# A change to a kernel

A Trainium2 kernel in raw Bass. Each change is traced through the code before it is run; then its result is given, and at the end why.

## The inputs

From the reference program:

~~~python
kernel_name = 'mk_adaln_d2_jaxref_r8_daa2c0'
~~~

The reference program's inputs, by name, type and shape:

~~~text
L0_attn_hidden_states: float32 [8, 512, 256]
L0_attn_w_qkv: float32 [256, 384]
L0_attn_k_pos: float32 [8, 16, 8]
L0_attn_v_pos: float32 [8, 16, 8]
L0_attn_k_cw1: float32 [128, 128]
L0_attn_k_cb1: float32 [128]
L0_attn_k_cw2: float32 [128, 8]
L0_attn_k_cb2: float32 [8]
L0_attn_v_cw1: float32 [128, 128]
L0_attn_v_cb1: float32 [128]
L0_attn_v_cw2: float32 [128, 8]
L0_attn_v_cb2: float32 [8]
L0_attn_mem_ck: float32 [8, 1, 8]
L0_attn_mem_cv: float32 [8, 1, 8]
L0_attn_w_gate: float32 [256, 96]
L0_attn_b_gate: float32 [96]
L0_attn_w_out: float32 [256, 256]
L0_ffn_gate_weight: float32 [32, 128, 256]
L0_ffn_up_weight: float32 [32, 128, 256]
L0_ffn_down_weight: float32 [32, 256, 128]
L0_ffn_topk_idx: int32 [2048, 4]
L0_ffn_topk_weight: float32 [2048, 4]
L0_c: float32 [8, 256]
L0_wmod: float32 [256, 1536]
L1_attn_c_attn_w: float32 [256, 768]
L1_attn_c_attn_b: float32 [768]
L1_attn_c_proj_w: float32 [256, 256]
L1_attn_c_proj_b: float32 [256]
L1_attn_cam_gate: float32 [128]
L1_attn_cam_w0: float32 [1]
L1_attn_cam_w1: float32 [1]
L1_ffn_ln_w: float32 [256]
L1_ffn_ff_ln_w: float32 [256]
L1_ffn_wq: float32 [256, 2048]
L1_ffn_wk: float32 [256, 512]
L1_ffn_wv: float32 [256, 512]
L1_ffn_wo: float32 [2048, 256]
L1_ffn_wg: float32 [256, 16]
L1_ffn_w1: float32 [16, 256, 256]
L1_ffn_w3: float32 [16, 256, 256]
L1_ffn_w2: float32 [16, 256, 256]
L1_c: float32 [8, 256]
L1_wmod: float32 [256, 1536]
~~~

## The kernel

This version passes the check below. Parts that the changes do not touch are left out, as marked.

~~~python
import math
from contextlib import ExitStack
import numpy as np
import concourse.bass as bass
from concourse import mybir
F32 = mybir.dt.float32
BF16 = mybir.dt.bfloat16
U32 = mybir.dt.uint32
I32 = mybir.dt.int32
ALU = mybir.AluOpType
ACT = mybir.ActivationFunctionType
AX = mybir.AxisListType.X
# ... lines 13 to 20 left out
        self.sem, self.n, self.total, self.values = sem, 0, 0, {}
    def tick(self, by=1):
        self.n += by
        return by
    def mark(self, step, by=1):
        self.n += by
        self.values[step] = self.n
        return by
    def at(self, step):
        return self.values[step] if step in self.values else 1
# ... lines 31 to 35 left out
    def take(self, signal, step):
        i = self.k % len(self.banks)
        self.k += 1
        old, self.held[i] = self.held[i], (signal, step)
        self.bank[step] = self.banks[i]
        return self.banks[i], old
    def of(self, step):
        return self.bank[step]
# ... lines 44 to 46 left out
    def wait_ge(self, sem, value):
        return self
    def then_inc(self, sem, by):
        return self
# ... lines 51 to 58 left out
def vacate(e, old):
    if old:
        e.wait_ge(old[0].sem, old[0].at(old[1]))
# ... lines 62 to 136 left out
def program(nc, D, out):
    with ExitStack() as top:
        def sem(n):
            return top.enter_context(nc.semaphore(n))
        def sig(n):
            return Signal(sem(n))
        def sbt(ctx, n, shape, dt=F32):
            return ctx.enter_context(nc.sbuf_tensor(n, shape, dt))
        engines = (nc.tensor, nc.vector, nc.scalar, nc.gpsimd, nc.sync)
        PS = top.enter_context(nc.psum_tensor("PS", [128, 8, 512], F32))
        ident = sbt(top, "ident", [128, 128])
        ones = sbt(top, "ones", [128, 128])
        mb2 = sbt(top, "mb", [128, 2, 3, 256])
# ... lines 150 to 153 left out
        xout = out.rearrange("b (i p) d -> p (b i) d", p=128)
# ... lines 155 to 169 left out
        def load_mod(e, sig_, slot, step, layer, half, b):
            e.dma_start(mb2[:, slot, :, :].rearrange("p c d -> p (c d)"),
                        D["modr"][b:b + 1, layer, 768 * half:768 * half + 768].to_broadcast([128, 768])
                        ).then_inc(sig_.sem, sig_.mark(step, 16))
# ... lines 174 to 176 left out
        def dve_moments(e, dve, b, X):
            for i in range(4):
                chain(e, dve)
                e.bn_stats(st6[:, i, :], X(4 * b + i)).then_inc(dve.sem, dve.tick())
                chain(e, dve)
                e.bn_aggr(mv[:, i, :], st6[:, i, :]).then_inc(dve.sem, dve.tick())
            chain(e, dve)
            e.tensor_scalar(rs[:, 0, :], mv[:, :, 1], EPS, None, ALU.add).then_inc(dve.sem, dve.mark(("var", b)))
        def dve_normalise(e, act, dve, b, X, dst, mb, rows=(0, 1, 2, 3)):
            if 0 in rows:
                e.wait_ge(act.sem, act.at(("root", b)))
# ... lines 188 to 194 left out
                                       ).then_inc(dve.sem, dve.mark(("norm", b)))
        def act_root(e, act, dve, b, kind="root", var="var"):
# ... lines 197 to 207 left out
            e.wait_ge(act.sem, act.at((name + "root", b)))
# ... lines 209 to 235 left out
        def phase_a(ctx, slots, owner):
            def sb(n, shape, dt=F32):
                return sbt(ctx, "a_" + n, shape, dt)
            wq = sb("wq", [128, 2, 704])
# ... lines 240 to 268 left out
            Xa = sb("X", [128, 12, 256])
            h = sb("h", [128, 4, 256])
            hT = sb("hT", [128, 2, 512])
# ... lines 272 to 297 left out
            acc = sb("acc", [128, 2, 4, 256])
# ... lines 299 to 305 left out
            to = sb("to", [128, 128])
            oT = sb("oT", [128, 2, 128])
            tmp = sb("tmp", [128, 256])
            c_b, c_b2 = sig("a_rows"), sig("a_rowmod")
            pe, dve, act, c_in = sig("a_tensor"), sig("a_vector"), sig("a_scalar"), sig("a_inputs")
            c_s, c_kv, c_kr, c_out = sig("a_split"), sig("a_kv"), sig("a_kr"), sig("a_out")
            c_t, c_l, c_p, pool_ = sig("a_tokens"), sig("a_lists"), sig("a_project"), sig("a_pool")
            c_c, c_id, c_ch, c_z, c_m = sig("a_cond"), sig("a_ident"), sig("a_choices"), sig("a_zeros"), sig("a_modr")
            c_w = [sig(f"a_wmod{i}") for i in range(2)]
# ... lines 315 to 317 left out
            hot = acc[:, 1, :, :].rearrange("p i d -> p (i d)").bitcast(BF16).rearrange("p (c e) -> p c e", c=64)
# ... lines 319 to 329 left out
            onesb = small[:, 1104:1168].bitcast(BF16)
# ... lines 331 to 336 stand in the diff
            c_max = [sig(f"a_max{i}") for i in range(2)]
# ... lines 338 to 340 left out
            def X(g):
# ... lines 342 to 354 left out
            def chained(n):
                _, b, i, hf, kind, _, _, _ = quads[n]
# ... lines 357 to 372 left out
            def steps(prepare, compressed, probe, shift, moved, score, times, fold, turn, project, close, after):
# ... lines 374 to 390 left out
                for s in range(quads[-1][0] + 5):
# ... lines 392 to 404 left out
                        first += 1
# ... lines 406 to 412 stand in the diff
                    order = [(k / parts, side.piece) for k in range(parts)]
# ... lines 414 to 429 left out
            def idle(*a):
                return iter(())
            def sync(e):
                def load_x(b):
                    if b >= 3:
                        e.wait_ge(c_out.sem, c_out.at(("x", b - 3)))
                    e.dma_start(Xa[:, 4 * (b % 3):4 * (b % 3) + 4, :], xin[:, 4 * b:4 * b + 4, :]
# ... lines 437 to 443 stand in the diff
                    yield
                    yield
                    e.wait_ge(c_kv.sem, c_kv.at(("kv", b)))
# ... lines 447 to 465 left out
                    for j, s in enumerate((0, 1, 0, 2, 0, 1)):
                        for z in range(2):
                            e.dma_start(K6[8 * j:8 * j + 8, y, z, :, :],
                                        D["scr"][s, 0:64, 2, :].rearrange("(c d) t -> d c t", d=8)
                                        ).then_inc(c_k6[y].sem, c_k6[y].mark(("k6", b), 16))
                    for _ in range(6):
# ... lines 472 to 477 stand in the diff
                        e.wait_ge(c_m.sem, c_m.at(("md", 1)))
                    e.wait_ge(c_s.sem, c_s.at(("s", b)))
# ... lines 480 to 493 left out
                def moved(b, i):
                    e.wait_ge(act.sem, act.at(("shT", b, i)))
                    for kind in range(2):
                        for s in range(3):
                            row = (80, 96)[kind] + s
                            e.dma_start(Q6[row:row + 1, :, 128 * i:128 * i + 128],
                                        shT[32 * s:32 * s + 32, i % 2, kind, :]
                                        ).then_inc(c_max[i % 2].sem, c_max[i % 2].mark(("max", 4 * b + i), 16))
                def close(b):
                    e.wait_ge(dve.sem, dve.at(("x", b, 3)))
# ... lines 504 to 510 stand in the diff
                    if k == 0:
                        e.wait_ge(dve.sem, dve.at(("norm", b + 2)))
                        e.dma_start(mb2[:, b % 2, 0:2, :].rearrange("p c d -> p (c d)"),
                                    D["modr"][b:b + 1, 0, 768:1280].to_broadcast([128, 512])
                                    ).then_inc(c_b2.sem, c_b2.mark(("rows", b), 16))
                    elif k == 7:
                        e.wait_ge(dve.sem, dve.at(("norm", 8 + b)))
                        e.dma_start(D["brow"][512 * b:512 * b + 512, :].rearrange("(i p) d -> p i d", p=128),
                                    Xa[:, 4 * (b % 3):4 * (b % 3) + 4, :]).then_inc(c_b.sem, c_b.mark(("rows", b), 16))
                    elif k == 8 and b < 4:
                        e.wait_ge(c_b.sem, c_b.at(("rows", b)))
# ... lines 522 to 528 left out
                    e.dma_start(t[:], D[n]).then_inc(c_p.sem, c_p.mark("project", 16))
# ... lines 530 to 541 left out
                                ).then_inc(c_in.sem, c_in.mark("all", 16))
# ... lines 543 to 550 left out
            def tensor(e):
                def prepare(b):
                    def project(c0, n, free, step):
                        p, old = RM.take(*free)
                        vacate(e, old)
# ... lines 556 to 563 stand in the diff
                    e.wait_ge(dve.sem, dve.at(("hT", b, 0)))
                    e.wait_ge(act.sem, act.at(("hT", b, 1)))
                    if b == 0:
                        e.wait_ge(c_p.sem, c_p.at("project"))
# ... lines 568 to 585 left out
                        e.wait_ge(c_in.sem, c_in.at("all"))
# ... lines 587 to 701 left out
                                     start=False, stop=True).then_inc(pe.sem, pe.mark(("top", b, u, kind, gs[0])))
# ... lines 703 to 711 left out
                             ).then_inc(pe.sem, pe.mark(("top", b, u, kind, gs[0])))
# ... lines 713 to 774 left out
                    e.wait_ge(dve.sem, dve.at(("acc", 4 * (4 * b + i) + 3)))
# ... lines 776 to 778 left out
                def project(b, i):
                    p, old = RP.take(dve, ("y", b, i))
                    vacate(e, old)
                    e.wait_ge(act.sem, act.at(("oT", b, i)))
                    for k in range(2):
                        e.matmul(p[:, 0:256], oT[:, k, :], wo[:, k, :], start=(k == 0), stop=(k == 1)
                                 ).then_inc(pe.sem, pe.mark(("y", b, i)))
# ... lines 786 to 814 left out
                e.wait_ge(c_id.sem, c_id.at("ident"))
                steps(prepare, compressed, probe, idle, moved, score, times, fold, turn, project, idle, idle)
# ... lines 817 to 825 stand in the diff
                    yield
# ... lines 827 to 847 left out
                        e.wait_ge(c_in.sem, c_in.at("all"))
# ... lines 849 to 919 left out
                            ).then_inc(c_ch.sem, c_ch.mark("all", 16))
# ... lines 921 to 929 left out
            def vector(e):
# ... lines 931 to 941 left out
                def split3_bits(dst, src, rest, step):
# ... lines 943 to 950 left out
                    e.tensor_tensor(rest, rest, dst[1], ALU.subtract).then_inc(dve.sem, dve.tick())
# ... lines 952 to 970 stand in the diff
                        dve_normalise(e, act, dve, b, X, h, mb, (k,))
                        if k < 3:
# ... lines 973 to 979 stand in the diff
                        starts()
# ... lines 981 to 986 left out
                        e.wait_ge(c_p.sem, c_p.at("project"))
# ... lines 988 to 1023 left out
                        e.wait_ge(c_in.sem, c_in.at("all"))
# ... lines 1025 to 1059 left out
                def compressed(b, i):
# ... lines 1061 to 1067 left out
                    e.tensor_reduce(z4[:, 0, :], cs[:], AX, ALU.max).then_inc(dve.sem, dve.mark(("top", b, i)))
# ... lines 1069 to 1124 left out
                    e.tensor_tensor(ac.rearrange("p (a d) -> p a d", d=8), ac.rearrange("p (a d) -> p a d", d=8),
# ... lines 1126 to 1131 stand in the diff
                    n = (96 if i else 128) if kind else 128 * i + 128
                    c = 4 * hh + gs[0]
                    e.wait_ge(pe.sem, pe.at(("top", b, u, kind, gs[0])))
# ... lines 1135 to 1137 left out
                                    ).then_inc(dve.sem, dve.mark(("top", b, u, kind, gs[0])))
# ... lines 1139 to 1143 left out
                def fold(n):
                    _, b, i, hf, kind, _, _, _ = quads[n]
# ... lines 1146 to 1159 left out
                    e.tensor_tensor(av, av, tv, ALU.add).then_inc(dve.sem, dve.mark(("acc", c)))
                def after(b, k):
# ... lines 1162 to 1176 left out
                    elif 3 <= k < 7:
                        if k == 3:
                            e.wait_ge(c_out.sem, c_out.at(("x", b)))
                            e.wait_ge(c_b2.sem, c_b2.at(("rows", b)))
# ... lines 1181 to 1186 stand in the diff
                def choices():
                    e.wait_ge(c_ch.sem, c_ch.at("all"))
# ... lines 1189 to 1192 left out
                                    ).then_inc(dve.sem, dve.mark("hot"))
# ... lines 1194 to 1293 left out
            def pool(e):
                e.memset(v9[:], 1.0).then_inc(pool_.sem, pool_.tick())
                chain(e, pool_)
                e.memset(qsp[64:128, :, 2, :], 0.0).then_inc(pool_.sem, pool_.mark("zero"))
                e.dma_start(tok[:], D["tok"]).then_inc(c_t.sem, c_t.mark("tok", 16))
# ... lines 1299 to 1305 stand in the diff
                    yield
                    e.wait_ge(dve.sem, dve.at(("top", b, i)))
# ... lines 1308 to 1315 left out
                def times(n):
                    if n == 0:
                        e.wait_ge(dve.sem, dve.at("slots"))
                    if n % 3 == 0 and n < 192:
                        c = n // 3
                        e.wait_ge(act.sem, act.at(("exp", 3 * c, 3)))
                        e.indirect_dma_start(D["list"], bass.IndirectOffsetOnAxis(slots[:, c:c + 1], 0),
# ... lines 1323 to 1329 stand in the diff
                return sbt(ctx, "bc_" + n, shape, dt)
            T = 48
            lnw, wk, wv, wq, y0, h0, hT0, W = first
            order = (4, 5, 6, 7, 0, 1, 2, 3)
            Xs = sb("X", [128, 32, 256])
# ... lines 1335 to 1338 left out
            ids = sb("ids", [128, T, 2], U32)
# ... lines 1340 to 1350 left out
            mc = sb("mod", [128, 3, 3, 256])
            h = sb("h", [128, 4, 256])
            hT = sb("hT", [128, 2, 512])
# ... lines 1354 to 1380 left out
            def steps(front, main, tile, begin):
                for _ in front(0):
                    pass
                ahead, mains, t = iter(()), [], 0
                for s in range(94):
                    if s % 10 == 0 and s < 80:
                        mains.append(main(s // 10))
                    if s % 10 == 4 and s < 70:
                        ahead = front(s // 10 + 1)
                    if s >= 66:
                        begin(s - 77)
                    next(ahead, None)
                    for pieces in (mains[-3:-1], mains[-1:]):
                        if t < T + 2:
                            tile(t)
                            t += 1
                        for m in pieces:
                            next(m, None)
            def idle(*a):
                return iter(())
            def sync(e):
                def mod(n):
                    e.dma_start(mc[:, n % 3, :, :].rearrange("p c d -> p (c d)"),
                                D["modr"][order[n]:order[n] + 1, 1, 0:768].to_broadcast([128, 768])
                                ).then_inc(c_mc[n % 3].sem, c_mc[n % 3].mark(n, 16))
                def rows(b):
                    e.dma_start(Xs[:, 4 * b:4 * b + 4, :], xout[:, 4 * b:4 * b + 4, :]
                                ).then_inc(c_x[b].sem, c_x[b].mark("x", 16))
# ... lines 1409 to 1424 left out
                def begin(k):
# ... lines 1426 to 1430 left out
                    elif k == -1:
                        for w, n in ((wk, "wk1"), (wq, "wq1"), (wv, "wv1")):
                            e.dma_start(w[:], D[n]).then_inc(c_fw.sem, c_fw.tick(16))
# ... lines 1434 to 1448 stand in the diff
                e.dma_start(ba[:], D["ba1"]).then_inc(c_in.sem, c_in.tick(16))
                e.dma_start(bv[:], D["bv1"].to_broadcast([128, 256])).then_inc(c_in.sem, c_in.tick(16))
                e.dma_start(lw[:, 0:1], D["cw0"]).then_inc(c_in.sem, c_in.tick(16))
                e.dma_start(lw[:, 1:2], D["cw1c"]).then_inc(c_in.sem, c_in.tick(16))
# ... lines 1453 to 1467 stand in the diff
                for t in range(T):
# ... lines 1469 to 1484 left out
                                                 ).then_inc(c_y[b].sem, c_y[b].mark("rows", 16))
# ... lines 1486 to 1489 left out
                        e.wait_ge(c_in.sem, c_in.at("all"))
                    pe_columns(e, pe, dve, act, R, "hT", (dve, ("norm", n)), h, n)
                    yield
                    e.wait_ge(dve.sem, dve.at(("hT", n, 0)))
                    e.wait_ge(act.sem, act.at(("hT", n, 1)))
# ... lines 1495 to 1648 left out
                        e.wait_ge(dve.sem, dve.at(("top", n, kind, i)))
# ... lines 1650 to 1688 left out
                            e.wait_ge(c_w.sem, c_w.at("all"))
                        e.wait_ge(c_x[b].sem, c_x[b].at("x"))
                        e.wait_ge(c_y[b].sem, c_y[b].at("rows"))
# ... lines 1692 to 1720 left out
                        e.wait_ge(pe.sem, pe.at(("hT", n - 1, 1)))
# ... lines 1722 to 1730 left out
                        e.wait_ge(c_in.sem, c_in.at("all"))
# ... lines 1732 to 1805 left out
                                        ).then_inc(dve.sem, dve.mark(("top", n, kind, i)))
# ... lines 1807 to 1844 left out
                            e.wait_ge(act.sem, act.at(("hroot", 99)))
# ... lines 1846 to 1876 left out
        def phase_d(ctx, slots, owner, tally, ti, tt, first):
# ... lines 1878 to 1889 left out
            HT = sb("HT", [128, 2, 512])
# ... lines 1891 to 1900 left out
            lg = sb("lg", [128, 4, 16])
            top = sb("top", [128, 4, 8])
# ... lines 1903 to 1921 left out
            c_in, c_b, c_n, c_x, c_o = sig("d_inputs"), sig("d_table"), sig("d_new"), sig("d_x"), sig("d_out")
            c_mb = [sig(f"d_mod{i}") for i in range(2)]
            c_q = [sig(f"d_q{i}") for i in range(4)]
            c_k = [sig(f"d_k{i}") for i in range(2)]
            c_p = [sig(f"d_pairs{i}") for i in range(2)]
            S = Ring([PS[:, 0:2, :], PS[:, 2:4, :]])
            TX = Ring([PS[:, 4, :], PS[:, 5, :], PS[:, 6, :], PS[:, 7, :]])
# ... lines 1929 to 1942 left out
            projects = []
# ... lines 1944 to 1964 stand in the diff
                for m in sorted(ahead):
# ... lines 1966 to 1979 stand in the diff
                    if n >= 5 and n % 2 and (n - 5) // 2 < 4 * N:
                        turn((n - 5) // 2, 0)
                    if n < 8 * N:
# ... lines 1983 to 1988 stand in the diff
                        if 0 <= b < 8 and n - 64 * (b + 1) in late:
                            after(*late[n - 64 * (b + 1)], b)
                    if n < 7 * N and n % N in ahead:
                        before(*ahead[n % N], n // N + 1)
            def idle(*a):
                return iter(())
            def sync(e):
                def before(piece, k, b):
# ... lines 1997 to 2000 left out
                        e.wait_ge(dve.sem, dve.at(("lg", b - 2)))
# ... lines 2002 to 2013 left out
                def after(piece, k, b):
# ... lines 2015 to 2017 left out
                    elif piece == "x2":
                        if b < 7:
                            e.wait_ge(dve.sem, dve.at(("norm", b + 1)))
# ... lines 2021 to 2023 left out
                        if b == 7:
# ... lines 2025 to 2028 left out
                            e.dma_start(tab, D["tiles"]).then_inc(c_b.sem, c_b.mark("table", 16))
                            e.dma_start(lte, D["lte"]).then_inc(c_b.sem, c_b.mark("table", 16))
# ... lines 2031 to 2038 stand in the diff
                        for s in range(2):
                            if kind == "q":
                                r, sem_ = 64 * (g % 2) + 32 * s, c_q[a % 2 * 2 + c]
# ... lines 2042 to 2052 stand in the diff
                    for k in range(2):
                        p, old = TX.take(act, (name, b, k))
# ... lines 2055 to 2059 left out
                def before(piece, k, b):
                    if piece == "hT" and b:
                        columns("hT", h, ("h", b), b)
                def after(piece, k, b):
# ... lines 2064 to 2068 left out
                        e.wait_ge(act.sem, act.at(("HT", b)))
# ... lines 2070 to 2072 left out
                                         start=(k == 0), stop=(k == 1)).then_inc(pe.sem, pe.mark(("lg", b)))
                    elif piece == "rank":
                        p, old = TX.take(dve, ("rank", b))
                        vacate(e, old)
                        e.wait_ge(dve.sem, dve.at(("hot", b)))
                        e.matmul(p[:, 0:64], below[:], hot[:].rearrange("p i e -> p (i e)"), start=True, stop=False)
                        for i in range(1, 4):
                            for j in range(i):
                                e.matmul(p[:, 16 * i:16 * i + 16], onesb[:], hot[:, j, :], start=False,
                                         stop=(i == 3 and j == 2))
# ... lines 2083 to 2106 stand in the diff
                    p, old = S.take(act, ("exp", n))
# ... lines 2108 to 2113 left out
                    for r in range(2):
                        rows = slice(64 * r, 64 * r + 64)
# ... lines 2116 to 2157 left out
                        e.wait_ge(c_in.sem, c_in.at("all"))
# ... lines 2159 to 2166 left out
            def scalar(e):
                def before(piece, k, b):
# ... lines 2169 to 2176 left out
                            e.wait_ge(pe.sem, pe.at(("hT", b, k)))
                            e.activation(hT2[:, b % 2, k, :], TX.of(("hT", b, k)), ACT.Copy
                                         ).then_inc(act.sem, act.mark(("hT", b, k)))
                        act.mark(("hT", b), 0)
                def after(piece, k, b):
                    if piece == "h2root":
                        act_root(e, act, dve, b, "h2root", "h2var")
                    elif piece == "HT":
                        for k in range(2):
                            e.wait_ge(pe.sem, pe.at(("HT", b, k)))
                            e.activation(HT[:, k, :], TX.of(("HT", b, k)), ACT.Copy
                                         ).then_inc(act.sem, act.mark(("HT", b, k)))
                        act.mark(("HT", b), 0)
# ... lines 2190 to 2201 stand in the diff
                    nk = 128 * i + 128
# ... lines 2203 to 2224 left out
            def vector(e):
                def moments(row, i):
                    chain(e, dve)
                    e.bn_stats(st6[:, i, :], row).then_inc(dve.sem, dve.tick())
                    chain(e, dve)
                    e.bn_aggr(mv[:, i, :], st6[:, i, :]).then_inc(dve.sem, dve.tick())
# ... lines 2231 to 2241 left out
                        e.wait_ge(act.sem, act.at((name + "root", b)))
# ... lines 2243 to 2262 left out
                            e.wait_ge(c_mb[b % 2].sem, c_mb[b % 2].at(("mod", b)))
# ... lines 2264 to 2272 left out
                                e.wait_ge(pe.sem, pe.at(("HT", b - 2)))
# ... lines 2274 to 2283 left out
                            e.wait_ge(pe.sem, pe.at(("hT", b + 1)))
# ... lines 2285 to 2294 left out
                        e.tensor_tensor(xb[:], xb[:], y, ALU.add).then_inc(dve.sem, dve.mark(("xa", b)))
                    elif piece == "lg":
                        e.wait_ge(pe.sem, pe.at(("lg", b)))
                        e.tensor_copy(lg[:].rearrange("p i e -> p (i e)"), TX.of(("lg", b))[:, 0:64]
                                      ).then_inc(dve.sem, dve.mark(("lg", b)))
# ... lines 2300 to 2307 left out
                                        ).then_inc(dve.sem, dve.mark(("ge", b)))
# ... lines 2309 to 2317 left out
                                        ).then_inc(dve.sem, dve.mark(("hot", b)))
                    elif piece == "rank":
                        p = TX.of(("rank", b))
                        e.wait_ge(pe.sem, pe.at(("rank", b)))
# ... lines 2322 to 2326 left out
                                        ).then_inc(dve.sem, dve.mark(("rank", b)))
                    elif piece == "gates":
                        e.wait_ge(act.sem, act.at(("ge", b)))
# ... lines 2330 to 2357 left out
                def table():
# ... lines 2359 to 2386 left out
                    e.tensor_tensor(tt[:, 1, :], tl[:, 0, :], tl[:, 2, :], ALU.subtract).then_inc(dve.sem, dve.tick())
# ... lines 2388 to 2405 stand in the diff
                    nk = 128 * i + 128
                    if n == 0:
                        e.wait_ge(c_in.sem, c_in.at("all"))
# ... lines 2409 to 2430 left out
                def collect(J):
                    b, _, i, _, _ = unit(4 * J)
# ... lines 2433 to 2438 left out
            def pool(e):
                def after(piece, j, b):
                    if piece == "meta":
                        if j == 0:
                            e.wait_ge(dve.sem, dve.at(("pos", b)))
                            e.wait_ge(c_n.sem, c_n.at("new"))
                        for m in (2 * j, 2 * j + 1):
# ... lines 2446 to 2453 stand in the diff
                        kind_, a_, c_ = previous[key]
                        sem_ = c_q[a_ % 2 * 2 + c_] if kind_ == "q" else c_k[c_]
                        e.wait_ge(sem_.sem, sem_.at(previous[key]))
                    e.wait_ge(dve.sem, dve.at(key))
                    e.tensor_tensor(rr[:, 0, :], tr_[:, 0, 0, :], tr_[:, 1, 1, :], ALU.subtract
                                    ).then_inc(pool_.sem, pool_.tick())
                    e.tensor_tensor(rr[:, 1, :], tr_[:, 0, 1, :], tr_[:, 1, 0, :], ALU.add
                                    ).then_inc(pool_.sem, pool_.mark(key))
                def scores(n):
                    if n:
# ... lines 2464 to 2477 stand in the diff
                                    zr[:, n % 7, :].unsqueeze(2).to_broadcast([128, 2, nk]), ALU.mult
                                    ).then_inc(pool_.sem, pool_.mark(("p", n)))
                steps(idle, after, project, scores, idle, idle, idle, idle, idle)
            return ((tensor, vector, scalar, pool, sync),
                    (pe, dve, act, pool_, c_in, c_r, c_wo, c_b, c_n, c_x, c_o, *c_mb, *c_q, *c_k, *c_p), (S, TX))
        def phase_e(ctx, ti, tt, W):
            def sb(n, shape, dt=F32):
                return sbt(ctx, "e_" + n, shape, dt)
            T = 72
            Xs = sb("X", [128, 32, 256])
            place = sb("place", [128, 1])
            kept = sb("kept", [128, 144])
            to = sb("to", [128, 8, 2], U32)
# ... lines 2491 to 2516 left out
                def rows(t):
                    if t >= 4:
                        e.wait_ge(pe.sem, pe.at(("xT", t - 4)))
                        e.wait_ge(dve.sem, dve.at(("gates", t - 4)))
                    for a in range(2):
                        k = 2 * t + a
                        row = e.value_load(ti[0:1, 0, k:k + 1], min_val=0, max_val=17 * 4096 - 128)
                        e.dma_start(xg[:, t % 4, a, :], D["xrow"][bass.ds(row, 128), :]
                                    ).then_inc(c_g[t % 4].sem, c_g[t % 4].mark(("rows", t), 16))
# ... lines 2526 to 2529 left out
                                ).then_inc(c_gb.sem, c_gb.mark("all", 16))
# ... lines 2531 to 2562 left out
                    e.wait_ge(c_g[t % 4].sem, c_g[t % 4].at(("rows", t)))
# ... lines 2564 to 2709 left out
        W = sbt(top, "W", [128, 24576])
# ... lines 2711 to 2782 left out
def kernel(**inputs):
# ... lines 2784 to 2787 left out
    for name, a in layouts({k: np.asarray(v) for k, v in inputs.items()}).items():
        arrays["in_" + name] = a
        aps[name] = nc.dram_tensor("in_" + name, a.shape, mybir.dt.from_np(a.dtype), kind="ExternalInput").ap()
    aps["kvs"] = nc.dram_tensor("kvs", (128, 512), F32, kind="Internal").ap()
    aps["list"] = nc.dram_tensor("list", (96 * 128, 1), U32, kind="Internal").ap()
    aps["brow"] = nc.dram_tensor("brow", (2048, 256), F32, kind="Internal").ap()
    aps["yrow"] = nc.dram_tensor("yrow", (96 * 128, 256), F32, kind="Internal").ap()
    aps["scr"] = nc.dram_tensor("scr", (3, 128, 3, 512), BF16, kind="Internal").ap()
    aps["xrow"] = nc.dram_tensor("xrow", (17 * 4096, 265), F32, kind="Internal").ap()
# ... lines 2797 to 2803 left out
~~~

## The check

Each version is built for the chip and then run in the instruction-level simulator with its race detector on. The run must end, and the outputs must be finite and agree with the reference within bounds. A version can fail by a data race, a semaphore race, a deadlock, NaN or inf, wrong values, a read of memory that it has not written, or a refusal by the build. The simulator fills memory that was never written with NaN and refuses most reads of bytes that still belong to an earlier tile. The race detector takes semaphore waits and drains, with what follows from them, as order. Queue order serves between TensorE's matmuls and transposes, except in the row-tile case below; on another engine it does not order a compute instruction's write after an earlier compute instruction's read, whatever the distance. It also counts as data races, when nothing orders them, two engines on one PSUM bank and 32-partition quadrant, reads included; two matmuls from different row tiles of one tiling mode into one bank and quadrant; and two Pool instructions in which different Q7 cores both read or both write the same 16 partitions, the cores being counted from each operand's start partition. A wait on an engine's compute instruction covers its earlier compute instructions. Most reads of SBUF or PSUM bytes last written under another tensor's name are refused, padding included.

## Change 1, to the kernel above

~~~diff
--- before.py
+++ after.py
@@ -331,6 +331,7 @@
             silu = small[:, 1168:1200].rearrange("p (l k b) -> p l k b", l=2, k=2)
             c_x = [sig(f"a_x{i}") for i in range(3)]
             c_mb = [sig(f"a_mod{i}") for i in range(2)]
+            c_gate = [sig(f"a_gate{i}") for i in range(2)]
             c_k6 = [sig(f"a_k6{i}") for i in range(2)]
             c_q6 = [sig(f"a_q6{i}") for i in range(2)]
             c_sel = [sig(f"a_sel{i}") for i in range(2)]
@@ -406,7 +407,7 @@
                     if not work and ended < first:
                         work = [(multiply, ended, s)]
                         ended += 1
-                    want = (2.2 * (u + 1) if u < 15 else 33 + 32 * (u - 14) / 15) if b < 8 else 0
+                    want = (2.2 * (u + 1) if u < 15 else 33 + 30 * (u - 14) / 15) if b < 8 else 0
                     parts = math.ceil(max(want - ran, 0))
                     ran += parts
                     looks = [(probe, b, u, *look) for look in probes(u // 8)] if b < 8 else []
@@ -437,7 +438,7 @@
                                 ).then_inc(c_x[b % 3].sem, c_x[b % 3].mark(("x", b), 16))
                 def prepare(b):
                     y = b % 2
-                    for _ in range(10):
+                    for _ in range(8):
                         yield
                     e.wait_ge(dve.sem, dve.at(("kv", b)))
                     e.dma_start(D["kvs"], kv[:]).then_inc(c_kv.sem, c_kv.mark(("kv", b), 16))
@@ -472,6 +473,12 @@
                         yield
                 def compressed(b, i):
                     qc = slice(128 * i, 128 * i + 128)
+                    if i == 1 and 1 <= b < 7:
+                        y = (b + 1) % 2
+                        e.wait_ge(dve.sem, dve.at(("norm", 8 + b - 3 if 3 <= b < 7 else b - 1)))
+                        e.dma_start(mb2[:, y, 0:2, :].rearrange("p c d -> p (c d)"),
+                                    D["modr"][b + 1:b + 2, 0, 0:512].to_broadcast([128, 512])
+                                    ).then_inc(c_mb[y].sem, c_mb[y].mark(("mod", b + 1), 16))
                     if b:
                         e.wait_ge(pe.sem, pe.at(("scored", b - 1, i)))
                     elif i == 0:
@@ -504,7 +511,8 @@
                     e.dma_start(xout[:, 4 * b:4 * b + 4, :], Xa[:, 4 * (b % 3):4 * (b % 3) + 4, :]
                                 ).then_inc(c_out.sem, c_out.mark(("x", b), 16))
                     if b + 2 < 8:
-                        load_mod(e, c_mb[b % 2], b % 2, ("mod", b + 2), 0, 0, b + 2)
+                        e.dma_start(mb2[:, b % 2, 2, :], D["modr"][b + 2:b + 3, 0, 512:768].to_broadcast([128, 256])
+                                    ).then_inc(c_gate[b % 2].sem, c_gate[b % 2].mark(("gate", b + 2), 16))
                     if b == 4:
                         load_x(7)
                 def after(b, k):
@@ -556,8 +564,10 @@
                         for k in range(2):
                             e.matmul(p[0:n, :], wq[:, k, c0:c0 + n], hT[:, k, :], start=(k == 0), stop=(k == 1)
                                      ).then_inc(pe.sem, pe.mark(step))
-                    for _ in range(6):
-                        yield
+                    yield
+                    yield
+                    yield
+                    yield
                     pe_columns(e, pe, dve, act, RM, "hT", (dve, ("norm", b)), h, b)
                     yield
                     yield
@@ -817,9 +827,8 @@
             def scalar(e):
                 def prepare(b):
                     y = b % 2
-                    yield
                     act_root(e, act, dve, b)
-                    for _ in range(6):
+                    for _ in range(5):
                         yield
                     act_columns(e, pe, act, RM, "hT", hT, 0, b)
                     yield
@@ -952,19 +961,20 @@
                     yield 1
                     chain(e, dve)
                     e.tensor_copy(dst[2], rest).then_inc(dve.sem, dve.mark(step))
+                def moments(b):
+                    e.wait_ge(c_x[b % 3].sem, c_x[b % 3].at(("x", b)))
+                    dve_moments(e, dve, b, X)
                 def prepare(b):
                     y = b % 2
                     mb = mb2[:, y, :, :]
-                    e.wait_ge(c_x[b % 3].sem, c_x[b % 3].at(("x", b)))
-                    dve_moments(e, dve, b, X)
                     if b == 0:
+                        moments(0)
                         groups()
                         modulation(0)
                         gates(0)
                         prefix()
                         modulation(1)
                         total()
-                    yield
                     yield
                     e.wait_ge(c_mb[y].sem, c_mb[y].at(("mod", b)))
                     for k in range(4):
@@ -973,7 +983,7 @@
                             yield 1
                     if b == 0:
                         gates(1)
-                    for _ in range(5):
+                    for _ in range(4):
                         yield
                     dve_columns(e, pe, dve, RM, "hT", hT, 0, b)
                     if b == 0:
@@ -1126,6 +1136,8 @@
                                     z4[:, 3, :].unsqueeze(2).to_broadcast([128, 32, 8]), ALU.mult
                                     ).then_inc(dve.sem, dve.tick())
                     yield
+                    if i == 3 and b < 7:
+                        moments(b + 1)
                     yield
                 def probe(b, u, kind, gs):
                     i, hh = u // 8, u % 8
@@ -1181,6 +1193,8 @@
                         dve_normalise(e, act, dve, 8 + b, lambda g: X(g - 32), Xa[:, 4 * (b % 3):4 * (b % 3) + 4, :],
                                       mb2[:, b % 2, :, :], (k - 3,))
                 def project(b, i):
+                    if i == 0 and b >= 2:
+                        e.wait_ge(c_gate[b % 2].sem, c_gate[b % 2].at(("gate", b)))
                     e.wait_ge(pe.sem, pe.at(("y", b, i)))
                     dve_add_gated(e, dve, X(4 * b + i), RP.of(("y", b, i))[:, 0:256], tmp[:], mb2[:, b % 2, :, :],
                                   ("y", b, i), ("x", b, i))
@@ -1299,7 +1313,7 @@
                 e.dma_start(D["list"], D["list0"]).then_inc(c_t.sem, c_t.mark("tok", 16))
                 e.wait_ge(c_t.sem, c_t.at("tok"))
                 def prepare(b):
-                    for _ in range(21):
+                    for _ in range(19):
                         yield
                 def compressed(b, i):
                     yield
@@ -1323,7 +1337,7 @@
                                              tok[:, c // 4:c // 4 + 1], None).then_inc(c_l.sem, c_l.tick(16))
                 steps(prepare, compressed, idle, idle, idle, idle, times, idle, idle, idle, idle, idle)
             return ((tensor, vector, scalar, pool, sync),
-                    (pe, dve, act, c_in, c_c, c_id, c_ch, c_z, c_m, *c_w, c_s, c_kv, c_kr, c_out, c_t, c_l, c_p, c_b, c_b2, pool_, *c_x, *c_mb, *c_k6, *c_q6, *c_sel, *c_max),
+                    (pe, dve, act, c_in, c_c, c_id, c_ch, c_z, c_m, *c_w, c_s, c_kv, c_kr, c_out, c_t, c_l, c_p, c_b, c_b2, pool_, *c_x, *c_mb, *c_gate, *c_k6, *c_q6, *c_sel, *c_max),
                     (RP, RM, RO))
         def phase_bc(ctx, slots, owner, first):
             def sb(n, shape, dt=F32):
@@ -1434,15 +1448,27 @@
                 def tile(t):
                     if t + 3 < T:
                         weights(t + 3)
+                    if t == 0:
+                        e.dma_start(Xs[:, 20:32, :], xout[:, 20:32, :]).then_inc(c_x[5].sem, c_x[5].mark("x", 16))
+                        mod(1)
+                        mod(2)
+                    elif 8 <= t < 12:
+                        rows(t - 8)
+                    elif t == 12:
+                        e.dma_start(tw[:], D["tw"].rearrange("(i p) k -> p i k", p=128)).then_inc(c_w.sem, c_w.tick(16))
+                    elif 13 <= t < 17:
+                        a = t - 13
+                        e.dma_start(gb[:, a, :], D["modr"][a:a + 1, 0, 1280:1536].to_broadcast([128, 256])
+                                    ).then_inc(c_w.sem, c_w.mark("all", 16))
                     if t >= 2:
                         e.wait_ge(dve.sem, dve.at(("out", t - 2)))
                         e.dma_start(D["yrow"][256 * t - 512:256 * t - 256, :].rearrange("(p a) d -> p (a d)", a=2),
                                     ob[:, (t - 2) % 3, :, :].rearrange("p a d -> p (a d)")
                                     ).then_inc(c_o[(t - 2) % 3].sem, c_o[(t - 2) % 3].mark(t - 2, 16))
+                e.dma_start(ids[:], D["list"].rearrange("(t p a) c -> p t (a c)", p=128, a=2)
+                            ).then_inc(c_i.sem, c_i.mark("ids", 16))
                 e.dma_start(Xs[:, 16:20, :], xout[:, 16:20, :]).then_inc(c_x[4].sem, c_x[4].mark("x", 16))
                 mod(0)
-                e.dma_start(ids[:], D["list"].rearrange("(t p a) c -> p t (a c)", p=128, a=2)
-                            ).then_inc(c_i.sem, c_i.mark("ids", 16))
                 for t in range(3):
                     weights(t)
                 e.dma_start(wa[:], D["wa1"]).then_inc(c_in.sem, c_in.tick(16))
@@ -1453,15 +1479,6 @@
                 e.dma_start(bp[:], D["bp1"].to_broadcast([128, 256])).then_inc(c_in.sem, c_in.tick(16))
                 e.dma_start(cg[:], D["cg1"]).then_inc(c_in.sem, c_in.tick(16))
                 e.dma_start(wp[:], D["wp1"]).then_inc(c_in.sem, c_in.mark("all", 16))
-                mod(1)
-                mod(2)
-                e.dma_start(Xs[:, 20:32, :], xout[:, 20:32, :]).then_inc(c_x[5].sem, c_x[5].mark("x", 16))
-                for b in range(4):
-                    rows(b)
-                e.dma_start(tw[:], D["tw"].rearrange("(i p) k -> p i k", p=128)).then_inc(c_w.sem, c_w.tick(16))
-                for a in range(4):
-                    e.dma_start(gb[:, a, :], D["modr"][a:a + 1, 0, 1280:1536].to_broadcast([128, 256])
-                                ).then_inc(c_w.sem, c_w.mark("all", 16))
                 steps(idle, main, tile, begin)
             def pool(e):
                 e.wait_ge(c_i.sem, c_i.at("ids"))
@@ -1944,21 +1961,21 @@
             for b in range(-1, 8):
                 n = 64 * b + 1
                 if b >= 0:
-                    projects += [(n, ("v", b, 1)), (n + 12, ("k", b, 1))]
+                    projects += [(n if b else -9, ("v", b, 1)), (n + 12, ("k", b, 1))]
                     projects += [(n + 16 * hp + 4 + 4 * hh, ("q", 4 * b + hp + 1, hh)) for hp in range(3)
                                  for hh in range(2)]
                 if b < 7:
                     projects += [(n + 44, ("k", b + 1, 0)), (n + 52, ("q", 4 * b + 4, 0)), (n + 56, ("q", 4 * b + 4, 1)),
-                                 (n + 60 if b >= 0 else 1, ("v", b + 1, 0))]
+                                 (n + 60 if b >= 0 else -10, ("v", b + 1, 0))]
             projects.sort()
             turned = [key for n, key in projects if key[0] != "v"]
             previous = dict(zip(turned[1:], turned))
-            ahead = {24: ("x", 0), 28: ("stats", 0), 29: ("stats", 1), 30: ("root", 0), 31: ("norm", 0),
-                     32: ("norm", 1), 33: ("norm", 2), 34: ("norm", 3), 35: ("hstats", 0), 36: ("hstats", 1),
-                     38: ("hroot", 0), 39: ("h", 0), 40: ("h", 1), 41: ("hT", 0)}
+            ahead = {22: ("x", 0), 26: ("stats", 0), 27: ("stats", 1), 28: ("root", 0), 29: ("norm", 0),
+                     30: ("norm", 1), 31: ("norm", 2), 32: ("norm", 3), 33: ("hstats", 0), 34: ("hstats", 1),
+                     36: ("hroot", 0), 38: ("h", 0), 39: ("h", 1), 41: ("hT", 0)}
             late = {-22: ("x2", 0), -1: ("square", 0), 3: ("square", 1), 7: ("square", 2), 11: ("square", 3),
-                    12: ("h2root", 0), 14: ("h2", 0), 15: ("h2", 1), 16: ("HT", 0), 17: ("gate", 0),
-                    18: ("xa", 0), 19: ("lg", 0), 21: ("top", 0), 22: ("hot", 0), 23: ("ge", 0), 24: ("rank", 0),
+                    12: ("h2root", 0), 14: ("h2", 0), 15: ("h2", 1), 17: ("gate", 0), 18: ("HT", 0),
+                    19: ("xa", 0), 20: ("lg", 0), 21: ("top", 0), 22: ("hot", 0), 23: ("ge", 0), 24: ("rank", 0),
                     26: ("gates", 0), 27: ("place", 0)}
             late.update((28 + j, ("meta", j)) for j in range(8))
             def steps(before, after, project, scores, spread, turn, times, out_proj, collect):
@@ -1966,14 +1983,15 @@
                     before(*ahead[m], 0)
                 for n, key in projects:
                     if n < 0:
-                        project(*key)
+                        project(*key, 0)
+                        project(*key, 1)
                 for n in range(9 * N):
                     if n >= 13 and n % 4 == 1 and (n - 13) // 4 < 2 * N:
                         collect((n - 13) // 4)
                     if n < 8 * N:
                         for n_, key in projects:
                             if n_ == n:
-                                project(*key)
+                                project(*key, 0)
                         scores(n)
                     if n >= 6 and n % 2 == 0 and (n - 6) // 2 < 4 * N:
                         turn((n - 6) // 2, 1)
@@ -1983,6 +2001,9 @@
                         spread(n)
                     if n >= 10 and n % 4 == 2 and (n - 10) // 4 < 2 * N:
                         times((n - 10) // 4)
+                    for n_, key in projects:
+                        if n_ == n - 1 and n:
+                            project(*key, 1)
                     if n >= 12 and n % 4 == 0 and (n - 12) // 4 < 2 * N:
                         out_proj((n - 12) // 4)
                     for b in (n // N - 1, n // N):
@@ -2031,8 +2052,8 @@
                     elif piece == "lg":
                         e.wait_ge(dve.sem, dve.at(("xa", b)))
                         e.dma_start(xout[:, 4 * b:4 * b + 4, :], xb[:]).then_inc(c_o.sem, c_o.mark(("x", b), 16))
-                def project(kind, a, c):
-                    if kind == "v":
+                def project(kind, a, c, half):
+                    if kind == "v" or half == 0:
                         return
                     e.wait_ge(pool_.sem, pool_.at((kind, a, c)))
                     for g in range(4):
@@ -2042,11 +2063,19 @@
                                 e.dma_start(q[r:r + 32, a % 2, c, g // 2, :], rr[32 * g:32 * g + 32, s, :]
                                             ).then_inc(sem_.sem, sem_.mark((kind, a, c), 16))
                                 continue
-                            for r in (32 * s, 64 + 32 * s):
+                            for r in (32 * s, 64 + 32 * s) if a or c else (32 * s,):
                                 e.dma_start(kd[r:r + 32, c, g, :], rr[32 * g:32 * g + 32, s, :]
                                             ).then_inc(c_k[c].sem, c_k[c].mark((kind, a, c), 16))
+                def new(n):
+                    k = n - 5
+                    if 0 <= k < 17:
+                        e.dma_start(D["xrow"][4096 * k:4096 * k + 256, :], D["row0"]).then_inc(c_n.sem, c_n.tick(16))
+                    elif 17 <= k < 51:
+                        r = (k - 17) // 2 * 256
+                        e.dma_start(D[f"acc{k % 2}"][r:r + 256, :], D["zero0"].to_broadcast([256, 256])
+                                    ).then_inc(c_n.sem, c_n.mark("new", 16))
                 e.dma_start(rope[:], D["rope1"]).then_inc(c_r.sem, c_r.mark("rope", 16))
-                steps(before, after, project, idle, idle, idle, idle, idle, idle)
+                steps(before, after, project, new, idle, idle, idle, idle, idle)
             def tensor(e):
                 def columns(name, src, ready, b):
                     e.wait_ge(dve.sem, dve.at(ready))
@@ -2083,24 +2112,23 @@
                         for i in range(4):
                             e.matmul(p[:, 64:80], onesb[:], hot[:, i, :], start=(i == 0), stop=(i == 3)
                                      ).then_inc(pe.sem, pe.mark(("rank", b)))
-                def project(kind, a, c):
+                def project(kind, a, c, s):
                     b = a // 4 if kind == "q" else a
                     if b:
                         e.wait_ge(act.sem, act.at(("hT", b)))
-                    for s in range(2):
-                        p, old = TX.take(act if kind == "v" else dve, (kind, a, c, s))
-                        vacate(e, old)
-                        for k in range(2):
-                            for x in range(2):
-                                if kind == "v":
-                                    o = 128 * (2 * c + s) + 64 * x
-                                    l, r = hT2[:, b % 2, k, o:o + 64], wv[:, k, :]
-                                else:
-                                    w, o = (wq, 512 * (a % 4) + 256 * c) if kind == "q" else (wk, 256 * c)
-                                    o += 128 * s + 64 * x
-                                    l, r = w[:, k, o:o + 64], hT2[:, b % 2, k, :]
-                                e.matmul(p[64 * x:64 * x + 64, :], l, r, start=(k == 0), stop=(k == 1)
-                                         ).then_inc(pe.sem, pe.mark((kind, a, c, s)))
+                    p, old = TX.take(act if kind == "v" else dve, (kind, a, c, s))
+                    vacate(e, old)
+                    for k in range(2):
+                        for x in range(2):
+                            if kind == "v":
+                                o = 128 * (2 * c + s) + 64 * x
+                                l, r = hT2[:, b % 2, k, o:o + 64], wv[:, k, :]
+                            else:
+                                w, o = (wq, 512 * (a % 4) + 256 * c) if kind == "q" else (wk, 256 * c)
+                                o += 128 * s + 64 * x
+                                l, r = w[:, k, o:o + 64], hT2[:, b % 2, k, :]
+                            e.matmul(p[64 * x:64 * x + 64, :], l, r, start=(k == 0), stop=(k == 1)
+                                     ).then_inc(pe.sem, pe.mark((kind, a, c, s)))
                 def scores(n):
                     b, hp, i, hh, f = unit(n)
                     nk, a = 128 * i + 128, 4 * b + hp
@@ -2190,12 +2218,17 @@
                     elif piece == "ge":
                         e.wait_ge(dve.sem, dve.at(("ge", b)))
                         e.activation(ge[:], ge[:], ACT.Exp).then_inc(act.sem, act.mark(("ge", b)))
-                def project(kind, a, c):
+                def project(kind, a, c, s):
+                    if (kind, a, c, s) == ("k", 0, 0, 1):
+                        e.wait_ge(pool_.sem, pool_.at((kind, a, c)))
+                        for g in range(4):
+                            for x in range(2):
+                                e.dma_start(kd[64 + 32 * x:96 + 32 * x, c, g, :], rr[32 * g:32 * g + 32, x, :]
+                                            ).then_inc(c_k[c].sem, c_k[c].mark((kind, a, c), 16))
                     if kind == "v":
-                        for s in range(2):
-                            e.wait_ge(pe.sem, pe.at((kind, a, c, s)))
-                            e.activation(vt[:, a % 2, 2 * c + s, :], TX.of((kind, a, c, s)), ACT.Copy
-                                         ).then_inc(act.sem, act.mark((kind, a, c, s)))
+                        e.wait_ge(pe.sem, pe.at((kind, a, c, s)))
+                        e.activation(vt[:, a % 2, 2 * c + s, :], TX.of((kind, a, c, s)), ACT.Copy
+                                     ).then_inc(act.sem, act.mark((kind, a, c, s)))
                         act.mark((kind, a, c), 0)
                 def spread(n):
                     b, hp, i, hh, f = unit(n)
@@ -2388,18 +2421,17 @@
                     e.scalar_tensor_tensor(ti[:, 0, :], tt[:, 0, :], 4096.0, tl[:, 2, :], ALU.mult, ALU.add
                                            ).then_inc(dve.sem, dve.tick())
                     e.tensor_scalar(ti[:, 1, :], tt[:, 0, :], 15.0, None, ALU.min).then_inc(dve.sem, dve.mark("table"))
-                def project(kind, a, c):
+                def project(kind, a, c, s):
                     if kind == "v":
                         return
                     key, w = (kind, a, c), 0 if kind == "q" else 1
                     if key not in previous:
                         e.wait_ge(c_r.sem, c_r.at("rope"))
-                    if key in previous:
+                    if key in previous and s == 0:
                         e.wait_ge(pool_.sem, pool_.at(previous[key]))
-                    for s in range(2):
-                        e.wait_ge(pe.sem, pe.at((kind, a, c, s)))
-                        e.tensor_tensor(tr_[:, :, s, :], TX.of((kind, a, c, s)).unsqueeze(1).to_broadcast([128, 2, 512]),
-                                        rope[:, :, w, :], ALU.mult).then_inc(dve.sem, dve.mark((kind, a, c, s)))
+                    e.wait_ge(pe.sem, pe.at((kind, a, c, s)))
+                    e.tensor_tensor(tr_[:, :, s, :], TX.of((kind, a, c, s)).unsqueeze(1).to_broadcast([128, 2, 512]),
+                                    rope[:, :, w, :], ALU.mult).then_inc(dve.sem, dve.mark((kind, a, c, s)))
                     dve.mark(key, 0)
                 def scores(n):
                     b, hp, i, hh, f = unit(n)
@@ -2446,8 +2478,8 @@
                             e.indirect_dma_start(D["xrow"], bass.IndirectOffsetOnAxis(pos[:, b % 2, m:m + 1], 0),
                                                  h[:, m // 4, :], None
                                                  ).then_inc(c_p[b % 2].sem, c_p[b % 2].mark(("row", b), 16))
-                def project(kind, a, c):
-                    if kind == "v":
+                def project(kind, a, c, half):
+                    if kind == "v" or half == 0:
                         return
                     key = (kind, a, c)
                     if key in previous:
@@ -2464,14 +2496,7 @@
                         scale(n - 1)
                     if n == 8 * N - 1:
                         scale(n)
-                def new(k):
-                    if k < 17:
-                        e.dma_start(D["xrow"][4096 * k:4096 * k + 256, :], D["row0"]).then_inc(c_n.sem, c_n.tick(16))
-                    elif k < 51:
-                        r = (k - 17) // 2 * 256
-                        e.dma_start(D[f"acc{k % 2}"][r:r + 256, :], D["zero0"].to_broadcast([256, 256])).then_inc(c_n.sem, c_n.mark("new", 16))
                 def scale(n):
-                    new(n)
                     nk = 128 * (n // 4 % 4) + 128
                     e.wait_ge(dve.sem, dve.at(("inv", n)))
                     e.tensor_tensor(ef[:, n % 7, :, 0:nk], ef[:, n % 7, :, 0:nk],
~~~

### Trace

1. Hunks in order.
 - Phase a: adds `c_gate` (2 semaphores), alters the multiply quota, and cuts the yields in `prepare` on every engine.
 - Phase a: splits the modulation load. Rows 0:2 of `mb2` move to `compressed(b, 1)` on `c_mb`; row 2 stays in `close` on `c_gate`.
 - Phase a: `dve_moments` (st6, mv, rs) moves to `compressed(b, 3)` of the earlier batch, and `project` waits on `c_gate`.
 - Phase bc: reorders and spreads the sync loads (ids, Xs, mc, tw, gb).
 - Phase d: retimes `projects`, `ahead` and `late`; splits `project` into halves (TX banks 4 to 7, `tr_`, `vt`).
 - Phase d: moves `new` from Pool to sync (`c_n`).
 - Phase d: for `("k", 0, 0)` moves half the `kd` copies to the ScalarE queue, still on `c_k[0]`.

2. Slots of `mb2`. At b=1 the load is for mod 2, y=0, waiting for norm 0, the reader of mod 0. At b=2 it is mod 3, slot 1, norm 1. At b=3 it is mod 4, slot 0, and the wait is norm 8. Norm 8 belongs to `after(0)`, whose `("rows", 0)` copy took slot 0 after `dve.at(("norm", b + 2))`, that is norm 2. At b=6 it is mod 7, slot 1, norm 11, the reader of rows 3. Every overwrite therefore waits for the last reader.

3. Could sync block itself there? `compressed(3, 1)` waits for norm 8, which needs `c_b2` rows 0 from sync's own `after(0, 0)`. Whether that is issued earlier depends on the loop of `steps`, lines 374 to 404 and 414 to 429, left out. Nothing printed shows a cycle.

4. Gate row. `close(b)` waits for `("x", b, 3)`, the last use of row 2 in slot b%2, then loads gate b+2 and marks `c_gate[b % 2]`. `project(b, 0)` for b≥2 waits for that key. Batches 0 and 1 are outside this change and keep their initial load. The new semaphores are in the returned tuple.

5. Moments. `moments(b + 1)` writes mv and rs, which norm 8+b' may share. The lines of `after` with k below 3 (1162 to 1176) are left out, so the interleaving stays undecided. The `c_x` wait moved with the reads, and batch 0 still gets its own call.

6. Phase bc. Fronts run at s=4, 14, and so on; tiles go up to two per s. `mod(1)`, `mod(2)` and `c_x[5]` go out at tile 0, before the front at s=4. Main 4 (batch 0) starts at s=40, while tiles 8 to 16 run by about s=8. `c_w` still ends with its "all" mark on sync after one tick and four marks: 80. No wait comes ahead of its issue.

7. Phase d projects. Below zero: k(0,0) at -19, q(0,0) at -11, v(0,0) at -10, v(0,1) at -9, q(0,1) at -7. From zero on, starts are four apart (5, 9, 13, 21, ...), so half 1 at n+1 precedes the next half 0. On VectorE the first half waits for Pool's previous key, after which Pool no longer reads either half of `tr_`. `dve.mark(key, 0)` ends at the second half's count, so Pool waits for both halves. That closes.

8. `new` on sync: k = n−5 runs 0 to 50, giving 17 + 34 copies, all on `c_n`, and Pool waits for "new", the total of 816. All the increments are needed. The dtypes of `acc0` and `zero0` are not printed.

9. `late`: HT at 18 still precedes lg at 20, and xa at 19 precedes sync's lg. Whether the earlier `gate` piece touches HT's source lies in left-out lines.

10. Now `("k", 0, 0)`. ScalarE issues 4 × 2 = 8 copies, each `c_k[c].mark((kind, a, c), 16)`. Sync takes `(32 * s,)` because a and c are both 0: 4 × 2 = 8 more under the same key. The complete count is 16 × 16 = 256, as before, and the destinations are disjoint: 64 to 127 from ScalarE, 0 to 63 from sync.

11. What number does each waiter get? `mark` does `self.n += by` and `self.values[step] = self.n`, and `at` returns whatever stands in `values`. The no-op engine with `wait_ge` and `then_inc` points to a counting pass before the emitting pass; for the emitting pass to yield the same counts, `n` must start at 0 again. The engine functions are returned as (tensor, vector, scalar, pool, sync), matching `engines`. The driver itself is left out.

12. In that order, the counting pass leaves 256 in the key. Emitting tensor reads 256. Emitting scalar then marks 16, 32, ..., 128, overwriting the key with 128. Pool is emitted next, before sync raises it to 256. Before the change only sync marked this key, so Pool still saw the counting pass's 256.

13. Does Pool read that key? `turned` begins k(0,0), q(0,0), so `previous[("q",0,0)]` is `("k",0,0)`. `sem_` is `c_k[0]`, and `e.wait_ge(sem_.sem, sem_.at(previous[key]))` becomes a wait for 128. Pool then writes `rr[:, 0, :]` and `rr[:, 1, :]`, the source of all 16 copies.

14. Is 128 enough? The 16 copies start from two queues after the same Pool mark. The Trainium skill's DMA page says that engines finish independently, that increments of copies in flight on one semaphore can fill a count early, and that only the full count shows the data landed. Any mix of ScalarE and sync increments meets 128. No other printed wait orders Pool's overwrite after the rest: the VectorE wait `dve.at(key)` says nothing of those copies.

15. The fault sits on `c_k[0]`: a wait for 128 that different increments can meet, with the overwrite of `rr` racing the remaining reads behind it. The wait is met first, so a semaphore race ranks above the data race. It rests on the emission order that the returned tuple gives; a driver that freezes the values would remove it. The undecided `after` and `steps` lines rank below. The forecast is a semaphore race at Pool's first q projection.

Verdict before the run: it fails with a semaphore race (chance of passing: 41 in 100).

### Result

The version failed with a semaphore race.

~~~text
SemaphoreRace: Pool (I-53188) waits for semaphore $202 d_k0 >= 128, which can be met by SP (I-54968) (incremented it to 16), Activation (I-49392) (incremented it to 32), SP (I-54969) (incremented it to 48), Activation (I-49393) (incremented it to 64), SP (I-54970) (incremented it to 80), Activation (I-49394) (incremented it to 96), SP (I-54971) (incremented it to 112), Activation (I-49395) (incremented it to 128) and also by Activation (I-49394) (incremented it to 96), SP (I-54971) (incremented it to 112), Activation (I-49395) (incremented it to 128), SP (I-54972) (incremented it to 144), Activation (I-49396) (incremented it to 160), SP (I-54973) (incremented it to 176), Activation (I-49397) (incremented it to 192), SP (I-54974) (incremented it to 208): on hardware the wait may pass after either.
~~~

## Trying a fix

Steps 12 to 14 found it: Pool (I-53188) waits on `d_k0` for 128, which differing mixes of SP and Activation increments meet. ScalarE must count its copies without overwriting the key, whose 256 sync alone should mark. No other printed key has this slip.

~~~diff
--- before.py
+++ after.py
@@ -2225,5 +2225,5 @@
                             for x in range(2):
                                 e.dma_start(kd[64 + 32 * x:96 + 32 * x, c, g, :], rr[32 * g:32 * g + 32, x, :]
-                                            ).then_inc(c_k[c].sem, c_k[c].mark((kind, a, c), 16))
+                                            ).then_inc(c_k[c].sem, c_k[c].tick(16))
                     if kind == "v":
                         e.wait_ge(pe.sem, pe.at((kind, a, c, s)))
~~~

`tick` advances `n` by 128 and leaves the key alone; sync's eight marks then bring it to 256. Pool reads 256 from the counting pass, so its wait needs all 16 copies before `rr` changes. This relies on scalar preceding sync in both passes; the rising instruction numbers of Activation, Pool and SP agree for the emitting pass. The retimed `late` pieces and split halves in phase d could still hide a deadlock or a race. Chance of passing: 66 in 100.

The patched version passed the check.

The run confirms the cause: with ScalarE only counting, Pool waits for the full 256, and the simulator's check passes; the patched version was not run on a chip. The patch cures the fault and gives up nothing, as the copies stay split over two queues. That scalar precedes sync in the counting pass too rests on the left-out driver, though the passed check agrees with it. Retimings in phase d were not tested alone.

## Why change 1 failed

By the Trainium skill's DMA page, only the full count shows that every copy's data has landed. Before the change sync alone marked this key, so Pool, emitted earlier, still read the counting pass's full total. By that page a chip could be harmed too: Pool may overwrite `rr` while copies still read it (not run).

The trace in hindsight. The forecast was right, and steps 10 to 14 decided it. Step 7's "starts are four apart (5, 9, 13, 21, ...)" is false: 13 to 21 is eight, so four is the smallest gap; its conclusion stands. Step 1's "alters the multiply quota" is wrong too: `want` sets `parts`, the number of `side.piece` entries in `order`, not the `multiply` work; nothing in the forecast rests on it.

Step 11's emission order was inferred from the tuple, the driver being left out; the message's value and its instruction numbers support it. Step 12's "Emitting tensor reads 256" rests on left-out lines. The pass clears, in the simulator, the doubts left open in steps 3, 5, 8 and 9. The race on `rr` named as second is absent from the patched version, whose Pool waits for all 16 copies.

To carry over. When copies under one marked key are split over two engines, check which value each waiter reads while the engines are emitted in turn, and that a waiter which needs every copy reads the count reached once all of that key's increments are in. An increment that a `wait_ge` does not count makes that wait a semaphore race only if it is ordered neither after the wait nor after the increments that the wait counted.
